# A change to a kernel

A Trainium2 kernel in raw Bass. Each change is traced through the code before it is run; then its result is given, and at the end why.

## The inputs

From the reference program:

~~~python
kernel_name = 'mk_rec_standalone_d1_rec_r8_3d0e9f'
_drawn_inputs = setup_inputs
def setup_inputs(seed: int=0):
    np.random.seed(seed)
    _w = jnp.asarray
    def _rec_inputs():
        import jax
        import jax.numpy as jnp
        _rk = jax.random.key(seed)
        r_inputs = -0.000520686 + 1.00062 * jax.random.normal(jax.random.fold_in(_rk, 1), (512, 256), jnp.float32)
        return r_inputs
    r_inputs = _rec_inputs()
    def _L0_rec_setup():
        import jax, jax.numpy as jnp
        import numpy as np
        NUM_FIELDS = 32
        EMBED_DIM = 64
        CIN_UNITS = [128, 128, 128]
        BATCH = 1024
        key = jax.random.key(seed)
        ks = jax.random.split(key, 9)
        inputs = jax.random.normal(ks[0], (BATCH, NUM_FIELDS * EMBED_DIM), dtype=jnp.float32)
        W1 = jax.random.normal(ks[1], (CIN_UNITS[0], NUM_FIELDS * NUM_FIELDS), dtype=jnp.float32) * 0.02
        b1 = jax.random.normal(ks[2], (CIN_UNITS[0],), dtype=jnp.float32) * 0.02
        W2 = jax.random.normal(ks[3], (CIN_UNITS[1], NUM_FIELDS * CIN_UNITS[0]), dtype=jnp.float32) * 0.02
        b2 = jax.random.normal(ks[4], (CIN_UNITS[1],), dtype=jnp.float32) * 0.02
        W3 = jax.random.normal(ks[5], (CIN_UNITS[2], NUM_FIELDS * CIN_UNITS[1]), dtype=jnp.float32) * 0.02
        b3 = jax.random.normal(ks[6], (CIN_UNITS[2],), dtype=jnp.float32) * 0.02
        fc_W = jax.random.normal(ks[7], (1, sum(CIN_UNITS)), dtype=jnp.float32) * 0.02
        fc_b = jax.random.normal(ks[8], (1,), dtype=jnp.float32) * 0.02
        return {'inputs': inputs, 'W1': W1, 'b1': b1, 'W2': W2, 'b2': b2, 'W3': W3, 'b3': b3, 'fc_W': fc_W, 'fc_b': fc_b}
    _L0_rec_all = _L0_rec_setup()
    _L0_rec_in = {k: v for k, v in _L0_rec_all.items() if k in ('W1', 'b1', 'W2', 'b2', 'W3', 'b3', 'fc_W', 'fc_b')}
    del _L0_rec_all
    return {'r_inputs': r_inputs, 'L0_rec_W1': _L0_rec_in['W1'], 'L0_rec_b1': _L0_rec_in['b1'], 'L0_rec_W2': _L0_rec_in['W2'], 'L0_rec_b2': _L0_rec_in['b2'], 'L0_rec_W3': _L0_rec_in['W3'], 'L0_rec_b3': _L0_rec_in['b3'], 'L0_rec_fc_W': _L0_rec_in['fc_W'], 'L0_rec_fc_b': _L0_rec_in['fc_b']}
def setup_inputs(seed=0):
    import zlib
    import numpy as np
    out = dict(_drawn_inputs(seed))
    spreads = {}
    factors = {}
    for name, (base, spread) in spreads.items():
        noise = np.random.default_rng([zlib.crc32(name.encode()), seed]).standard_normal(out[name].shape)
        drawn = base * np.exp(spread * noise) if base else spread * noise
        out[name] = jnp.asarray(drawn.astype(out[name].dtype))
    for name, factor in factors.items():
        out[name] = (out[name] * factor).astype(out[name].dtype)
    return out
~~~

## The kernel

This version passes the check below. Parts that the changes do not touch are left out, as marked.

~~~python
from contextlib import ExitStack
import concourse.bass as bass
from concourse import mybir
P = 128
B = 64
H = 32
D = 64
M = 128
COLS = B * D
N = 512
CHUNKS = COLS // N
J = 4
TILES = 4
HALF = H // 2
HALVES = 2
PER_HALF = TILES // HALVES
PAIRED = 4
EVEN, LIN = TILES, TILES + 2
W_PARTS, A_PARTS = TILES + 2, TILES + 3
TERM_HI, TERM_LO, TERM_HI2, TERMS = 0, 32, 64, 96
PICKED = 6
X_BUFS = 4
ROUNDS, FIELDS = 4, 4
EXT = H + HALF
FC2_COL = EXT - 1
V_COLS = 64
def cin_kernel(nc, x, xl, xr, w1, w2, w3, vecs, fc_b, out):
    f32 = mybir.dt.float32
    f32r = mybir.dt.float32r
    ALU = mybir.AluOpType
    ACT = mybir.ActivationFunctionType
    AX = mybir.AxisListType
    scratch = nc.dram_tensor("a_by_fields", (EXT * EXT, M), f32, kind="Internal").ap()
    ctx = ExitStack()
    with ctx:
        def sb(name, shape, dt=f32):
            return ctx.enter_context(nc.sbuf_tensor(name, shape, dt))
        def pb(name, shape):
            return ctx.enter_context(nc.psum_tensor(name, shape, f32))
        def sem(name):
            return ctx.enter_context(nc.semaphore(name))
        early = ExitStack()
        def early_sb(name, shape, dt=f32):
            return early.enter_context(nc.sbuf_tensor(name, shape, dt))
# ... lines 45 to 48 left out
        w1_sb = early_sb("w1_sb", [P, 2, W_PARTS, M])
# ... lines 50 to 55 left out
        x16 = early_sb("x16", [P, 2, N])
        z16_hi = early_sb("z16_hi", [P, N], f32r)
        z16_lo = early_sb("z16_lo", [P, N], f32r)
        at_sb = early_sb("at_sb", [P, ROUNDS, N])
        early.close()
        feat = sb("feat", [P, CHUNKS, 2, TILES, N], f32r)
        x1 = sb("x1", [P, CHUNKS, N])
        xs = sb("xs", [P, CHUNKS, N], f32r)
        zz = sb("zz", [TERMS, PAIRED, N], f32r)
# ... lines 65 to 83 left out
        z_ps = pb("z_ps", [P, 2, PER_HALF, N])
        x1_ps = [pb("x1_ps0", [P, N]), pb("x1_ps1", [P, N])]
        a_ps = pb("a_ps", [P, 2, N])
        vt_ps = a_ps[:, 0, 0:M]
        v_ps = a_ps[:, 1, 0:P]
        q_ps = a_ps[:, 1, N - 1:N]
        y_ps = x1_ps[0][0:1, 0:B]
        x_here = [sem(f"x_here{i}") for i in range(X_BUFS)]
        r_here = [sem(f"r_here{i}") for i in range(2)]
        vec_in, w1_in, x16_in, xp_in = sem("vec_in"), sem("w1_in"), sem("x16_in"), sem("xp_in")
        w3_in = [sem(f"w3_in{i}") for i in range(4)]
        w2_in = [sem(f"w2_in{i}") for i in range(ROUNDS)]
        zz_ready, zz_saved, w1_rest_in, out_done = sem("zz_ready"), sem("zz_saved"), sem("w1_rest_in"), sem("out_done")
        a_out, f_main_in, f_rest_in = sem("a_out"), sem("f_main_in"), sem("f_rest_in")
        xs_hi, xs_lo, picked = sem("xs_hi"), sem("xs_lo"), sem("picked")
        z_done, hi_done = sem("z_done"), sem("hi_done")
        lo_done = [sem("lo_done_a"), sem("lo_done_b")]
        z16_done, hi16_done, lo16_done, xsum_done = sem("z16_done"), sem("hi16_done"), sem("lo16_done"), sem("xsum_done")
        pick32_done, pick_done = sem("pick32_done"), sem("pick_done")
        ident_done, ones_done, window_done = sem("ident_done"), sem("ones_done"), sem("window_done")
        spread_done = sem("spread_done")
        zeros_done, fcb_in = sem("zeros_done"), sem("fcb_in")
        fc2_done, b23_done = sem("fc2_done"), sem("b23_done")
        w_sum, w_hi_done, w_lo_done = sem("w_sum"), sem("w_hi_done"), sem("w_lo_done")
        f_sum, a_hi_done, a_lo_done = sem("f_sum"), sem("a_hi_done"), sem("a_lo_done")
        vt_ready, vt_saved, v_ready, v_saved = sem("vt_ready"), sem("vt_saved"), sem("v_ready"), sem("v_saved")
        q_ready, q_saved, a_ready, a_saved = sem("q_ready"), sem("q_saved"), sem("a_ready"), sem("a_saved")
        x1_ready, x1_saved = sem("x1_ready"), sem("x1_saved")
        b_ready, prod_done, acc_done = sem("b_ready"), sem("prod_done"), sem("acc_done")
        last_done = sem("last_done")
        total_done, y_ready, y_done = sem("total_done"), sem("y_ready"), sem("y_done")
        ZEROS, A_OUT, F_MAIN, F_REST = 4, 16 * 12, 16 * 2 * J, 16 * 5
        def of_half(half):
            return slice(half * PER_HALF, (half + 1) * PER_HALF)
        def count(c, half):
            return HALVES * c + half + 1
        def features_free(engine, c):
            if c == 4:
                engine.wait_ge(vt_ready, 1)
            if c == 5:
                engine.wait_ge(a_ready, ROUNDS)
            if c == 6:
                engine.wait_ge(a_lo_done, 2)
                engine.wait_ge(w_lo_done, 2)
                engine.wait_ge(v_ready, 1)
                engine.wait_ge(zz_ready, 2)
            if c == 7:
                engine.wait_ge(xsum_done, 4)
                engine.wait_ge(a_out, A_OUT)
        def field_bank(c, half):
            return z_ps[:, (c + half) % 2, :, :]
        def z_of(c, half):
            if half == 0:
                return field_bank(c, 0)
            if c < PICKED:
                return r_in[:, 1, of_half(c % 2), :]
            return r_in[:, c % 2, of_half(1), :]
        block = ctx.enter_context(nc.Block())
        @block.sync
        def _(sp):
            def load_x(c):
                if c >= X_BUFS:
                    sp.wait_ge(z_done, count(c - X_BUFS, 1))
                    sp.wait_ge(xs_lo, c - X_BUFS + 1)
                sp.dma_start(x_in[:, c % X_BUFS, :], xl[:, c * N:(c + 1) * N]).then_inc(x_here[c % X_BUFS], 16)
            def load_right(c):
                if c % 2 == 0:
                    sp.wait_ge(spread_done, 3)
                else:
                    sp.wait_ge(hi_done, count(PICKED - 1, 1))
                    sp.wait_ge(lo_done[1], PICKED)
                sp.dma_start(r_in[:, c % 2, :, :], xr[c]).then_inc(r_here[c % 2], 16)
            def load_w3(i):
                part = slice(i * 2 * M, (i + 1) * 2 * M)
                sp.dma_start(w3_sb[:, :, :].rearrange("q (g i) o -> q g (i o)", g=4)[:, :, part],
                             w3.rearrange("q (g io) -> q g io", g=4)[:, :, part]).then_inc(w3_in[i], 16)
            def load_w2(t):
                part = slice(t * N, (t + 1) * N)
                sp.dma_start(w2_sb[:, :].rearrange("o (g n) -> o g n", g=2)[:, :, part],
                             w2.rearrange("o (g n) -> o g n", g=2)[:, :, part]).then_inc(w2_in[t], 16)
            def store_a(rows, g, t, left):
                sp.dma_start(bass.AP(scratch.tensor, (left + FIELDS * t) * M, [[EXT * M, rows], [1, FIELDS * M]]),
                             at_sb[64 * g:64 * g + rows, t, :]).then_inc(a_out, 16)
            load_x(0)
            sp.dma_start(w1_sb[:, :, 0:TILES, :], w1[:, :, 0:TILES, :]).then_inc(w1_in, 16)
            load_x(1)
            load_w3(0)
            load_w3(1)
            load_x(2)
            load_w3(2)
            load_w3(3)
            load_x(3)
            load_w2(0)
            load_w2(1)
            load_x(4)
            load_w2(2)
            load_w2(3)
            sp.dma_start(w1_sb[:, :, EVEN:, :], w1[:, :, EVEN:, :]).then_inc(w1_rest_in, 16)
            load_x(5)
            load_x(6)
            for t in range(ROUNDS):
                sp.wait_ge(a_saved, t + 1)
                store_a(EXT, 0, t, 0)
                store_a(EXT, 1, t, HALF)
                store_a(H, 0, t, H)
            sp.wait_ge(zeros_done, ZEROS)
            sp.wait_ge(a_out, A_OUT)
            for j in range(J):
                sp.dma_start(f1[H * j:H * j + H, 0:TILES, :], bass.AP(
                    scratch.tensor, EXT * TILES * j * M, [[(EXT + 1) * M, H], [EXT * M, TILES], [1, M]])).then_inc(f_main_in, 16)
            for e in range(2):
                for f, first in ((f1, HALF * EXT), (f2, HALF)):
                    sp.dma_start(f[e:TERMS:2, EVEN + e, :], bass.AP(
                        scratch.tensor, first * M, [[0, 3], [(EXT + 1) * M, HALF], [1, M]])).then_inc(f_rest_in, 16)
            sp.dma_start(f1[0:TERMS, LIN, :], bass.AP(
                scratch.tensor, FC2_COL * EXT * M, [[0, 3], [M, H], [1, M]])).then_inc(f_rest_in, 16)
            load_right(PICKED)
            sp.wait_ge(lo16_done, 1)
            sp.dma_start(x16[:, :, :].rearrange("p g n -> p (g n)"),
                         x.rearrange("h (c n) -> (h c) n", c=4)).then_inc(xp_in, 16)
            load_x(7)
            load_right(PICKED + 1)
            sp.dma_start(fcb_sb[:, :], fc_b).then_inc(fcb_in, 16)
            sp.wait_ge(y_done, 1)
            sp.dma_start(out, y_sb[:, :]).then_inc(out_done, 16)
            sp.wait_ge(out_done, 16)
        @block.gpsimd
        def _(pool):
            def split_x(c):
                pool.wait_ge(x_here[c % X_BUFS], 16 * (c // X_BUFS + 1))
                pool.wait_ge(xs_hi, c + 1)
                rows = slice(TERM_LO, TERM_LO + H)
                nc.gpsimd.tensor_tensor(xs[rows, c, :], x_in[rows, c % X_BUFS, :], xs[rows, c, :].bitcast(f32),
                                        ALU.subtract).then_inc(xs_lo, 1)
            def lo(c):
                features_free(pool, c)
                pool.wait_ge(hi_done, count(c, 1))
                nc.gpsimd.tensor_tensor(feat[:, c, 1, of_half(1), :], z_of(c, 1),
                                        feat[:, c, 0, of_half(1), :].bitcast(f32), ALU.subtract).then_inc(lo_done[1], 1)
            def gather(c):
                pool.wait_ge(prod_done, c + 1)
                if c > 1:
                    pool.wait_ge(acc_done, c - 1)
                nc.gpsimd.tensor_tensor(x1[:, 0, :], x1[:, 0, :], x1[:, c, :], ALU.add).then_inc(acc_done, 1)
# ... lines 228 to 246 left out
            nc.gpsimd.affine_select(out=twice, in_=twice, compare_op=ALU.not_equal, fill=1.0, base=0,
                                    pattern=[[-1, PAIRED], [0, 2], [-PAIRED, H]],
                                    channel_multiplier=1).then_inc(spread_done, 1)
            pool.wait_ge(spread_done, 2)
            nc.gpsimd.tensor_copy(spread[:, :, :].rearrange("p t c -> p (t c)"), r_in[:, 0, 0, :]).then_inc(spread_done, 1)
            pool.wait_ge(vec_in, 16)
            pool.wait_ge(zeros_done, 2)
            nc.gpsimd.tensor_copy(window[:, H - 1:H], vec[:, 5:6]).then_inc(window_done, 1)
            nc.gpsimd.tensor_copy(v_st[:, FC2_COL:FC2_COL + 1], vec[:, 4:5]).then_inc(fc2_done, 1)
            nc.gpsimd.tensor_scalar(b23[:, :], vec[:, 1:3], float(D), 0.0, ALU.mult, ALU.add).then_inc(b23_done, 1)
            pool.wait_ge(x16_in, 16)
            nc.gpsimd.tensor_tensor(x16[:, 0, :], x16[:, 0, :], x16[:, 1, :], ALU.mult).then_inc(z16_done, 1)
            pool.wait_ge(z16_done, 1)
            split_x(1)
            pool.wait_ge(hi16_done, 1)
            pool.wait_ge(xs_lo, 2)
            nc.gpsimd.tensor_tensor(z16_lo[:, :], x16[:, 0, :], z16_hi[:, :].bitcast(f32),
                                    ALU.subtract).then_inc(lo16_done, 1)
            pool.wait_ge(lo16_done, 1)
            split_x(2)
            pool.wait_ge(xs_lo, 3)
            lo(0)
            pool.wait_ge(lo_done[1], 1)
            split_x(3)
            pool.wait_ge(xs_lo, 4)
            lo(1)
            pool.wait_ge(lo_done[1], 2)
            split_x(4)
            pool.wait_ge(xs_lo, 5)
            lo(2)
            pool.wait_ge(w1_rest_in, 16)
            nc.gpsimd.tensor_tensor(w1_sb[:, 0, EVEN:, :], w1_sb[:, 0, EVEN:, :], w1_sb[:, 1, EVEN:, :],
                                    ALU.add).then_inc(w_sum, 1)
            pool.wait_ge(w_sum, 2)
            split_x(5)
            pool.wait_ge(xs_lo, 6)
            lo(3)
            lo(4)
            lo(5)
            pool.wait_ge(lo_done[1], 6)
            split_x(6)
            pool.wait_ge(xp_in, 16)
            pool.wait_ge(xs_lo, 7)
            xp = x16[:, :, :].rearrange("p g (d b) -> p (g d) b", b=B)
            left, steps = D // 8, 0
            while left:
# ... lines 293 to 295 left out
                nc.gpsimd.tensor_tensor(dst, xp[:, 0:left, :], xp[:, left:2 * left, :],
                                        ALU.add).then_inc(xsum_done, 1)
                left, steps = left // 2, steps + 1
            lo(6)
# ... lines 300 to 307 left out
        def _(act):
            def copy(dst, src):
                return nc.scalar.activation(dst, src, ACT.Copy)
            def split_x(c):
                act.wait_ge(x_here[c % X_BUFS], 16 * (c // X_BUFS + 1))
                copy(xs[:, c, :], x_in[:, c % X_BUFS, :]).then_inc(xs_hi, 1)
            def hi(c, half):
                if half == 0:
                    features_free(act, c)
                act.wait_ge(z_done, count(c, half))
                copy(feat[:, c, 0, of_half(half), :], z_of(c, half)).then_inc(hi_done, 1)
            def save_x1(c):
                act.wait_ge(x1_ready, c + 1)
                nc.scalar.activation(x1[:, c, :], x1_ps[c % 2][:, :], ACT.Identity,
                                     bias=vec[:, 0:1]).then_inc(x1_saved, 1)
            def save_a(t):
                act.wait_ge(a_ready, t + 1)
                copy(at_sb[:, t, :], a_ps[:, t % 2, :]).then_inc(a_saved, 1)
            def save_zz(i):
                act.wait_ge(zz_ready, i + 1)
                copy(zz[:, 2 * i:2 * i + 2, :], a_ps[0:TERMS, :, :]).then_inc(zz_saved, 1)
            act.dma_start(x16[:, :, :], bass.AP(x.tensor, 0, [[N, P], [HALF * COLS, 2], [1, N]])).then_inc(x16_in, 16)
            act.dma_start(vec[:, :], vecs).then_inc(vec_in, 16)
            act.wait_ge(pick32_done, 4)
            shifted = bass.AP(pick32[:, :].tensor, 0, [list(pick32[:, :].ap[0]), [1, TILES], [TILES, J], [1, H]])
            copy(pick[:, :, :].rearrange("p k (j h) -> p k j h", j=J), shifted).then_inc(pick_done, 1)
            split_x(0)
            act.wait_ge(w_sum, 1)
            copy(w1_hi[:, 0:TILES, :], w1_sb[:, 0, 0:TILES, :]).then_inc(w_hi_done, 1)
            split_x(1)
            act.wait_ge(z16_done, 1)
            copy(z16_hi[:, :], x16[:, 0, :]).then_inc(hi16_done, 1)
            hi(0, 0)
            hi(0, 1)
            split_x(2)
            save_zz(0)
            hi(1, 0)
            split_x(3)
            hi(1, 1)
            act.wait_ge(vt_ready, 1)
            copy(vt_sb[:, :], vt_ps).then_inc(vt_saved, 1)
            act.wait_ge(v_ready, 1)
            act.wait_ge(zeros_done, 2)
            v_by_field = v_ps.rearrange("o (g c) -> o g c", g=4)[:, :, 0:8]
            copy(v_st[:, 0:H].rearrange("o (g c) -> o g c", g=4), v_by_field).then_inc(v_saved, 1)
            copy(v_st[:, H:H + 8], v_by_field[:, 0, :]).then_inc(v_saved, 1)
            copy(v_st[:, H + 8:H + 15], v_by_field[:, 1, 0:7]).then_inc(v_saved, 1)
            hi(2, 0)
            split_x(4)
            hi(2, 1)
            save_a(0)
            save_a(1)
            hi(3, 0)
            save_a(2)
            save_a(3)
            hi(3, 1)
            act.wait_ge(w_sum, 2)
            copy(w1_hi[:, EVEN:, :], w1_sb[:, 0, EVEN:, :]).then_inc(w_hi_done, 1)
            split_x(5)
            hi(4, 0)
            hi(4, 1)
            act.wait_ge(vec_in, 16)
            save_x1(0)
            save_x1(1)
            act.wait_ge(zeros_done, ZEROS)
            act.wait_ge(a_out, A_OUT)
            for j in range(J):
                k = 1 if j == 0 else 0
                act.dma_start(f2[H * j:H * j + H, k:TILES, :], bass.AP(
                    scratch.tensor, (TILES * j + k) * M, [[(EXT + 1) * M, H], [1, (TILES - k) * M]])).then_inc(f_main_in, 16)
            hi(5, 0)
            hi(5, 1)
            save_zz(1)
            act.wait_ge(v_saved, 1)
            copy(v_rep[:, :, :], v_st[:, 0:H].rearrange("o (h r) -> o h r", r=1).to_broadcast(
                [P, H, 4])).then_inc(v_saved, 1)
            save_x1(2)
            act.wait_ge(f_sum, 1)
            copy(a_hi[:, 0:TILES, :], f1[:, 0:TILES, :]).then_inc(a_hi_done, 1)
            save_x1(3)
            act.wait_ge(f_sum, 2)
            copy(a_hi[0:TERMS, TILES:, :], f1[0:TERMS, TILES:, :]).then_inc(a_hi_done, 1)
            split_x(6)
            save_x1(4)
            act.wait_ge(q_ready, 1)
            copy(q_sb[:, :], q_ps).then_inc(q_saved, 1)
            hi(6, 0)
            hi(6, 1)
            split_x(7)
            hi(7, 0)
# ... lines 398 to 402 left out
        def _(dve):
            def mult(c, half):
                tiles = of_half(half)
                dve.wait_ge(x_here[c % X_BUFS], 16 * (c // X_BUFS + 1))
                if c < PICKED:
                    dve.wait_ge(picked, count(c, half))
                    right = field_bank(c, half)
                    if half == 1 and c >= 2:
                        dve.wait_ge(hi_done, count(c - 2, 1))
                        dve.wait_ge(lo_done[1], c - 1)
                else:
                    dve.wait_ge(r_here[c % 2], 16)
                    right = r_in[:, c % 2, tiles, :]
                    if half == 0:
                        dve.wait_ge(z_done, count(c - 1, 1))
                        dve.wait_ge(lo_done[0], c - 1)
                left = x_in[:, c % X_BUFS, :].rearrange("p (k n) -> p k n", k=1).to_broadcast([P, PER_HALF, N])
                nc.vector.tensor_tensor(z_of(c, half), left, right, ALU.mult).then_inc(z_done, 1)
            def lo(c):
                features_free(dve, c)
                dve.wait_ge(z_done, count(c, 0))
                dve.wait_ge(hi_done, count(c, 0))
                nc.vector.tensor_tensor(feat[:, c, 1, of_half(0), :], z_of(c, 0),
                                        feat[:, c, 0, of_half(0), :].bitcast(f32), ALU.subtract).then_inc(lo_done[0], 1)
            def chunk(c):
                mult(c, 0)
                mult(c, 1)
                lo(c)
            def main_lo(whole, main_hi, main_lo, done):
                nc.vector.tensor_tensor(main_lo[:, :, :], whole[:, 0:TILES, :], main_hi[:, 0:TILES, :].bitcast(f32),
                                        ALU.subtract).then_inc(done, 1)
            def rest_lo(whole, main_hi, done):
                rows = slice(TERM_HI2, TERMS)
                nc.vector.tensor_tensor(main_hi[rows, EVEN:, :], whole[rows, EVEN:, :],
                                        main_hi[rows, EVEN:, :].bitcast(f32), ALU.subtract).then_inc(done, 1)
            def product(c):
                dve.wait_ge(x1_saved, c + 1)
                dve.wait_ge(b_ready, c + 1)
                nc.vector.scalar_tensor_tensor(out=x1[:, c, :], in0=a_ps[:, c % 2, :], scalar=vec[:, 3:4],
                                               in1=x1[:, c, :], op0=ALU.add, op1=ALU.mult).then_inc(prod_done, 1)
            dve.wait_ge(x_here[0], 16)
            dve.wait_ge(xs_hi, 1)
            rows = slice(TERM_LO, TERM_LO + H)
            nc.vector.tensor_tensor(xs[rows, 0, :], x_in[rows, 0, :], xs[rows, 0, :].bitcast(f32),
                                    ALU.subtract).then_inc(xs_lo, 1)
            dve.wait_ge(w1_in, 16)
            nc.vector.tensor_tensor(w1_sb[:, 0, 0:TILES, :], w1_sb[:, 0, 0:TILES, :], w1_sb[:, 1, 0:TILES, :],
                                    ALU.add).then_inc(w_sum, 1)
            mult(0, 0)
            dve.wait_ge(w_hi_done, 1)
            main_lo(w1_sb[:, 0, :, :], w1_hi, w1_lo, w_lo_done)
            mult(0, 1)
            lo(0)
            chunk(1)
            chunk(2)
            chunk(3)
            mult(4, 0)
            mult(4, 1)
            dve.wait_ge(w_hi_done, 2)
            rest_lo(w1_sb[:, 0, :, :], w1_hi, w_lo_done)
            lo(4)
            chunk(5)
            dve.wait_ge(f_main_in, F_MAIN)
            nc.vector.tensor_tensor(f1[:, 0:TILES, :], f1[:, 0:TILES, :], f2[:, 0:TILES, :], ALU.add).then_inc(f_sum, 1)
            dve.wait_ge(f_rest_in, F_REST)
            nc.vector.tensor_tensor(f1[0:TERMS, EVEN:LIN, :], f1[0:TERMS, EVEN:LIN, :], f2[0:TERMS, EVEN:, :],
                                    ALU.add).then_inc(f_sum, 1)
            dve.wait_ge(f_sum, 1)
            dve.wait_ge(a_hi_done, 1)
            main_lo(f1, a_hi, a_lo, a_lo_done)
            dve.wait_ge(f_sum, 2)
            dve.wait_ge(a_hi_done, 2)
            rest_lo(f1, a_hi, a_lo_done)
            chunk(6)
            product(0)
            product(1)
            chunk(7)
            for c in range(2, CHUNKS - 1):
                product(c)
            dve.wait_ge(acc_done, CHUNKS - 2)
            nc.vector.tensor_reduce(total[:, :], x1[:, 0, :].rearrange("p (d b) -> p b d", b=B),
                                    axis=AX.X, op=ALU.add).then_inc(total_done, 1)
            dve.wait_ge(x1_saved, CHUNKS)
            dve.wait_ge(b_ready, CHUNKS)
            for half in range(HALVES):
                cols = slice(half * N // 2, (half + 1) * N // 2)
                nc.vector.scalar_tensor_tensor(out=x1[:, CHUNKS - 1, cols], in0=a_ps[:, (CHUNKS - 1) % 2, cols],
                                               scalar=vec[:, 3:4], in1=x1[:, CHUNKS - 1, cols], op0=ALU.add,
                                               op1=ALU.mult).then_inc(last_done, 1)
            dve.wait_ge(y_ready, 1)
            dve.wait_ge(fcb_in, 16)
            nc.vector.tensor_scalar(y_sb[:, :], y_ps, fcb_sb[:, 0:1], 0.0, ALU.add, ALU.add).then_inc(y_done, 1)
        @block.tensor
        def _(pe):
            def pick_right(c, half):
                pe.wait_ge(xs_lo, c + 1)
                if c >= 1 and half == 0:
                    pe.wait_ge(z_done, count(c - 1, 1))
                if c >= 1 and half == 1:
                    pe.wait_ge(lo_done[0], c)
                for k in range(PER_HALF):
                    last = nc.tensor.matmul(field_bank(c, half)[:, k, :], pick[:, half * PER_HALF + k, :], xs[:, c, :],
                                            start=True, stop=True)
                last.then_inc(picked, 1)
            def terms(bank, c, half, weights, part, start=False):
                for k in range(half * PER_HALF, (half + 1) * PER_HALF):
                    nc.tensor.matmul(bank, weights[:, k, :], feat[:, c, part, k, :],
                                     start=(start and k == 0), stop=False)
            def x1_hi(c, half):
                if c >= 2 and half == 0:
                    pe.wait_ge(x1_saved, c - 1)
                pe.wait_ge(w_hi_done, 1)
                pe.wait_ge(hi_done, count(c, half))
                terms(x1_ps[c % 2][:, :], c, half, w1_hi, 0, start=(half == 0))
                pe.wait_ge(w_lo_done, 1)
                terms(x1_ps[c % 2][:, :], c, half, w1_lo, 0)
            def x1_lo(c, half):
                pe.wait_ge(lo_done[half], c + 1)
                terms(x1_ps[c % 2][:, :], c, half, w1_hi, 1)
            def x1_tail(c):
                pe.wait_ge(zz_saved, c % PAIRED // 2 + 1)
                pe.wait_ge(w_hi_done, 2)
                pe.wait_ge(w_lo_done, 2)
                nc.tensor.matmul(x1_ps[c % 2][:, :], w1_hi[0:TERMS, EVEN + c // PAIRED, :], zz[:, c % PAIRED, :],
                                 start=False, stop=True).then_inc(x1_ready, 1)
            def x1_product(c):
                for half in range(HALVES):
                    x1_hi(c, half)
                    x1_lo(c, half)
                x1_tail(c)
            def a_product(c):
# ... lines 534 to 545 left out
                for half in range(HALVES):
                    terms(bank, c, half, a_lo, 0)
                pe.wait_ge(xs_lo, c + 1)
                pe.wait_ge(a_lo_done, 2)
                nc.tensor.matmul(bank, a_hi[0:TERMS, LIN, :], xs[0:TERMS, c, :], start=False, stop=False)
                nc.tensor.matmul(bank, a_hi[0:TERMS, EVEN + c // PAIRED, :], zz[:, c % PAIRED, :],
                                 start=False, stop=True).then_inc(b_ready, 1)
            def v_part(n):
                if n == 0:
                    pe.wait_ge(window_done, 1)
                    pe.wait_ge(zz_saved, 1)
                pe.wait_ge(w3_in[n], 16)
                for i in range(2 * n, 2 * n + 2):
                    for g in range(4):
                        last = nc.tensor.matmul(vt_ps[32 * g:32 * g + 32, :], window[:, H - 1 - i:2 * H - 1 - i],
                                                w3_sb[:, 8 * g + i, :], start=(i == 0), stop=(i == 7))
                if n == 3:
                    last.then_inc(vt_ready, 1)
            def spread16(i):
                if i == 0:
                    pe.wait_ge(spread_done, 3)
                    pe.wait_ge(lo16_done, 1)
                else:
                    pe.wait_ge(a_saved, ROUNDS)
                for t in range(2):
                    rows = a_ps[0:TERMS, t, :]
                    nc.tensor.matmul(rows, spread[:, 2 * i + t, 0:TERMS], z16_hi[:, :], start=True, stop=False)
                    last = nc.tensor.matmul(rows, spread[:, 2 * i + t, H:H + TERMS], z16_lo[:, :], start=False, stop=True)
                last.then_inc(zz_ready, 1)
            def a_round(t):
                pe.wait_ge(w2_in[t], 16)
                if t == 0:
                    pe.wait_ge(v_saved, 3)
                    pe.wait_ge(fc2_done, 1)
                if t >= 2:
                    pe.wait_ge(a_saved, t - 1)
                for g in range(2):
                    first = HALF * M * g + N * t
                    last = nc.tensor.matmul(a_ps[64 * g:64 * g + 64, t % 2, :], v_st[:, :],
                                            w2_sb[:, first:first + N], start=True, stop=True)
                last.then_inc(a_ready, 1)
            pe.wait_ge(pick_done, 1)
            pick_right(0, 0)
            pick_right(0, 1)
            x1_hi(0, 0)
            pick_right(1, 0)
            pick_right(1, 1)
            spread16(0)
            x1_lo(0, 0)
            v_part(0)
            v_part(1)
            v_part(2)
            pick_right(2, 0)
            v_part(3)
            pick_right(2, 1)
            pe.wait_ge(ident_done, 2)
            pe.wait_ge(vt_saved, 1)
            nc.tensor.transpose(v_ps, vt_sb[:, :], ident[:, :]).then_inc(v_ready, 1)
            x1_hi(0, 1)
            a_round(0)
            pick_right(3, 0)
            a_round(1)
            pick_right(3, 1)
            a_round(2)
            a_round(3)
            pick_right(4, 0)
            x1_lo(0, 1)
            pick_right(4, 1)
            x1_hi(1, 0)
            x1_lo(1, 0)
            x1_hi(1, 1)
            pick_right(5, 0)
            x1_lo(1, 1)
            x1_tail(0)
            x1_tail(1)
            pick_right(5, 1)
            spread16(1)
            x1_product(2)
            x1_product(3)
            x1_product(4)
            pe.wait_ge(v_saved, 4)
            pe.wait_ge(zz_saved, 2)
            nc.tensor.matmul(q_ps, v_rep[:, :, :].rearrange("p h r -> p (h r)"), vec[:, 1:2],
                             start=True, stop=True).then_inc(q_ready, 1)
            a_product(0)
            a_product(1)
# ... lines 632 to 655 left out
def fields():
    left = [[h for j in range(J) for h in range(H)] for k in range(TILES)]
    right = [[(h + TILES * j + k) % H for j in range(J) for h in range(H)] for k in range(TILES)]
    for e in range(2):
        rows = [p // 2 % HALF if p < TERMS and p % 2 == e else None for p in range(P)]
        left.append(rows)
        right.append([None if h is None else h + HALF for h in rows])
    return left, right
def kernel(**inputs):
# ... lines 665 to 669 left out
    left, right = fields()
    w1_in = np.asarray(inputs["L0_rec_W1"]).reshape(M, H, H)
    w1 = np.zeros((P, 2, W_PARTS, M), np.float32)
# ... lines 673 to 691 left out
    args = [nc.dram_tensor(n, a.shape, _mybir.dt.from_np(a.dtype), kind="ExternalInput").ap()
            for n, a in arrays.items()]
    args.append(nc.dram_tensor("y", (1, B), _mybir.dt.float32, kind="ExternalOutput").ap())
# ... lines 695 to 698 left out
~~~

## The check

Each version is built for the chip and then run in the instruction-level simulator with its race detector on. The run must end, and the outputs must be finite and agree with the reference within bounds. A version can fail by a data race, a semaphore race, a deadlock, NaN or inf, wrong values, a read of memory that it has not written, or a refusal by the build. The simulator fills memory that was never written with NaN and refuses most reads of bytes that still belong to an earlier tile.

## Change 1, to the kernel above

~~~diff
--- before.py
+++ after.py
@@ -18,7 +18,7 @@
 EVEN, LIN = TILES, TILES + 2
 W_PARTS, A_PARTS = TILES + 2, TILES + 3
 TERM_HI, TERM_LO, TERM_HI2, TERMS = 0, 32, 64, 96
-PICKED = 6
+PICKED = 4
 X_BUFS = 4
 ROUNDS, FIELDS = 4, 4
 EXT = H + HALF
@@ -58,6 +58,7 @@
         z16_lo = early_sb("z16_lo", [P, N], f32r)
         at_sb = early_sb("at_sb", [P, ROUNDS, N])
         early.close()
+        blank = at_sb[:, 1, :].bitcast(mybir.dt.bfloat16)
         feat = sb("feat", [P, CHUNKS, 2, TILES, N], f32r)
         x1 = sb("x1", [P, CHUNKS, N])
         xs = sb("xs", [P, CHUNKS, N], f32r)
@@ -84,8 +85,8 @@
         z_ps = pb("z_ps", [P, 2, PER_HALF, N])
         x1_ps = [pb("x1_ps0", [P, N]), pb("x1_ps1", [P, N])]
         a_ps = pb("a_ps", [P, 2, N])
-        vt_ps = a_ps[:, 0, 0:M]
-        v_ps = a_ps[:, 1, 0:P]
+        vt_ps = x1_ps[1][:, 0:M]
+        v_ps = x1_ps[1][:, M:M + P]
         q_ps = a_ps[:, 1, N - 1:N]
         y_ps = x1_ps[0][0:1, 0:B]
         x_here = [sem(f"x_here{i}") for i in range(X_BUFS)]
@@ -101,7 +102,7 @@
         z16_done, hi16_done, lo16_done, xsum_done = sem("z16_done"), sem("hi16_done"), sem("lo16_done"), sem("xsum_done")
         pick32_done, pick_done = sem("pick32_done"), sem("pick_done")
         ident_done, ones_done, window_done = sem("ident_done"), sem("ones_done"), sem("window_done")
-        spread_done = sem("spread_done")
+        spread_done, blank_done = sem("spread_done"), sem("blank_done")
         zeros_done, fcb_in = sem("zeros_done"), sem("fcb_in")
         fc2_done, b23_done = sem("fc2_done"), sem("b23_done")
         w_sum, w_hi_done, w_lo_done = sem("w_sum"), sem("w_hi_done"), sem("w_lo_done")
@@ -112,7 +113,7 @@
         b_ready, prod_done, acc_done = sem("b_ready"), sem("prod_done"), sem("acc_done")
         last_done = sem("last_done")
         total_done, y_ready, y_done = sem("total_done"), sem("y_ready"), sem("y_done")
-        ZEROS, A_OUT, F_MAIN, F_REST = 4, 16 * 12, 16 * 2 * J, 16 * 5
+        ZEROS, A_OUT, F_MAIN, F_REST = 4, 16 * 8, 16 * 2 * J, 16 * 5
         def of_half(half):
             return slice(half * PER_HALF, (half + 1) * PER_HALF)
         def count(c, half):
@@ -138,6 +139,10 @@
             if c < PICKED:
                 return r_in[:, 1, of_half(c % 2), :]
             return r_in[:, c % 2, of_half(1), :]
+        def store_a(engine, rows, g, t, rounds, left):
+            engine.wait_ge(a_saved, t + rounds)
+            engine.dma_start(bass.AP(scratch.tensor, (left + FIELDS * t) * M, [[EXT * M, rows], [1, rounds * FIELDS * M]]),
+                             at_sb[64 * g:64 * g + rows, t:t + rounds, :]).then_inc(a_out, 16)
         block = ctx.enter_context(nc.Block())
         @block.sync
         def _(sp):
@@ -147,11 +152,11 @@
                     sp.wait_ge(xs_lo, c - X_BUFS + 1)
                 sp.dma_start(x_in[:, c % X_BUFS, :], xl[:, c * N:(c + 1) * N]).then_inc(x_here[c % X_BUFS], 16)
             def load_right(c):
-                if c % 2 == 0:
+                if c == PICKED:
                     sp.wait_ge(spread_done, 3)
                 else:
-                    sp.wait_ge(hi_done, count(PICKED - 1, 1))
-                    sp.wait_ge(lo_done[1], PICKED)
+                    sp.wait_ge(hi_done, count(max(c - 2, PICKED - 1), 1))
+                    sp.wait_ge(lo_done[1], max(c - 1, PICKED))
                 sp.dma_start(r_in[:, c % 2, :, :], xr[c]).then_inc(r_here[c % 2], 16)
             def load_w3(i):
                 part = slice(i * 2 * M, (i + 1) * 2 * M)
@@ -161,9 +166,6 @@
                 part = slice(t * N, (t + 1) * N)
                 sp.dma_start(w2_sb[:, :].rearrange("o (g n) -> o g n", g=2)[:, :, part],
                              w2.rearrange("o (g n) -> o g n", g=2)[:, :, part]).then_inc(w2_in[t], 16)
-            def store_a(rows, g, t, left):
-                sp.dma_start(bass.AP(scratch.tensor, (left + FIELDS * t) * M, [[EXT * M, rows], [1, FIELDS * M]]),
-                             at_sb[64 * g:64 * g + rows, t, :]).then_inc(a_out, 16)
             load_x(0)
             sp.dma_start(w1_sb[:, :, 0:TILES, :], w1[:, :, 0:TILES, :]).then_inc(w1_in, 16)
             load_x(1)
@@ -173,19 +175,20 @@
             load_w3(2)
             load_w3(3)
             load_x(3)
-            load_w2(0)
-            load_w2(1)
+            for t in range(ROUNDS):
+                load_w2(t)
+            sp.dma_start(x16[:, :, :], bass.AP(x.tensor, 0, [[N, P], [HALF * COLS, 2], [1, N]])).then_inc(x16_in, 16)
+            sp.dma_start(w1_sb[:, :, EVEN:, :], w1[:, :, EVEN:, :]).then_inc(w1_rest_in, 16)
             load_x(4)
-            load_w2(2)
-            load_w2(3)
-            sp.dma_start(w1_sb[:, :, EVEN:, :], w1[:, :, EVEN:, :]).then_inc(w1_rest_in, 16)
+            load_right(4)
             load_x(5)
+            store_a(sp, EXT, 0, 0, 2, 0)
+            store_a(sp, EXT, 1, 0, 2, HALF)
+            store_a(sp, H, 0, 0, 2, H)
+            for t in range(2, ROUNDS):
+                store_a(sp, EXT, 0, t, 1, 0)
+                store_a(sp, EXT, 1, t, 1, HALF)
             load_x(6)
-            for t in range(ROUNDS):
-                sp.wait_ge(a_saved, t + 1)
-                store_a(EXT, 0, t, 0)
-                store_a(EXT, 1, t, HALF)
-                store_a(H, 0, t, H)
             sp.wait_ge(zeros_done, ZEROS)
             sp.wait_ge(a_out, A_OUT)
             for j in range(J):
@@ -197,12 +200,13 @@
                         scratch.tensor, first * M, [[0, 3], [(EXT + 1) * M, HALF], [1, M]])).then_inc(f_rest_in, 16)
             sp.dma_start(f1[0:TERMS, LIN, :], bass.AP(
                 scratch.tensor, FC2_COL * EXT * M, [[0, 3], [M, H], [1, M]])).then_inc(f_rest_in, 16)
-            load_right(PICKED)
+            load_right(5)
+            load_x(7)
             sp.wait_ge(lo16_done, 1)
             sp.dma_start(x16[:, :, :].rearrange("p g n -> p (g n)"),
                          x.rearrange("h (c n) -> (h c) n", c=4)).then_inc(xp_in, 16)
-            load_x(7)
-            load_right(PICKED + 1)
+            load_right(6)
+            load_right(7)
             sp.dma_start(fcb_sb[:, :], fc_b).then_inc(fcb_in, 16)
             sp.wait_ge(y_done, 1)
             sp.dma_start(out, y_sb[:, :]).then_inc(out_done, 16)
@@ -254,15 +258,12 @@
             nc.gpsimd.tensor_copy(window[:, H - 1:H], vec[:, 5:6]).then_inc(window_done, 1)
             nc.gpsimd.tensor_copy(v_st[:, FC2_COL:FC2_COL + 1], vec[:, 4:5]).then_inc(fc2_done, 1)
             nc.gpsimd.tensor_scalar(b23[:, :], vec[:, 1:3], float(D), 0.0, ALU.mult, ALU.add).then_inc(b23_done, 1)
-            pool.wait_ge(x16_in, 16)
-            nc.gpsimd.tensor_tensor(x16[:, 0, :], x16[:, 0, :], x16[:, 1, :], ALU.mult).then_inc(z16_done, 1)
-            pool.wait_ge(z16_done, 1)
+            pool.wait_ge(w1_in, 16)
+            nc.gpsimd.tensor_tensor(w1_sb[:, 0, 0:TILES, :], w1_sb[:, 0, 0:TILES, :], w1_sb[:, 1, 0:TILES, :],
+                                    ALU.add).then_inc(w_sum, 1)
+            pool.wait_ge(w_sum, 1)
             split_x(1)
-            pool.wait_ge(hi16_done, 1)
             pool.wait_ge(xs_lo, 2)
-            nc.gpsimd.tensor_tensor(z16_lo[:, :], x16[:, 0, :], z16_hi[:, :].bitcast(f32),
-                                    ALU.subtract).then_inc(lo16_done, 1)
-            pool.wait_ge(lo16_done, 1)
             split_x(2)
             pool.wait_ge(xs_lo, 3)
             lo(0)
@@ -270,19 +271,27 @@
             split_x(3)
             pool.wait_ge(xs_lo, 4)
             lo(1)
+            pool.wait_ge(x16_in, 16)
             pool.wait_ge(lo_done[1], 2)
-            split_x(4)
-            pool.wait_ge(xs_lo, 5)
-            lo(2)
+            nc.gpsimd.tensor_tensor(x16[:, 0, :], x16[:, 0, :], x16[:, 1, :], ALU.mult).then_inc(z16_done, 1)
             pool.wait_ge(w1_rest_in, 16)
             nc.gpsimd.tensor_tensor(w1_sb[:, 0, EVEN:, :], w1_sb[:, 0, EVEN:, :], w1_sb[:, 1, EVEN:, :],
                                     ALU.add).then_inc(w_sum, 1)
+            pool.wait_ge(z16_done, 1)
+            pool.wait_ge(hi16_done, 1)
+            nc.gpsimd.tensor_tensor(z16_lo[:, :], x16[:, 0, :], z16_hi[:, :].bitcast(f32),
+                                    ALU.subtract).then_inc(lo16_done, 1)
+            lo(2)
+            lo(3)
+            pool.wait_ge(f_sum, 1)
+            lo(4)
             pool.wait_ge(w_sum, 2)
+            pool.wait_ge(lo16_done, 1)
+            pool.wait_ge(lo_done[1], 5)
+            split_x(4)
             split_x(5)
+            lo(5)
             pool.wait_ge(xs_lo, 6)
-            lo(3)
-            lo(4)
-            lo(5)
             pool.wait_ge(lo_done[1], 6)
             split_x(6)
             pool.wait_ge(xp_in, 16)
@@ -326,21 +335,17 @@
             def save_zz(i):
                 act.wait_ge(zz_ready, i + 1)
                 copy(zz[:, 2 * i:2 * i + 2, :], a_ps[0:TERMS, :, :]).then_inc(zz_saved, 1)
-            act.dma_start(x16[:, :, :], bass.AP(x.tensor, 0, [[N, P], [HALF * COLS, 2], [1, N]])).then_inc(x16_in, 16)
             act.dma_start(vec[:, :], vecs).then_inc(vec_in, 16)
             act.wait_ge(pick32_done, 4)
             shifted = bass.AP(pick32[:, :].tensor, 0, [list(pick32[:, :].ap[0]), [1, TILES], [TILES, J], [1, H]])
             copy(pick[:, :, :].rearrange("p k (j h) -> p k j h", j=J), shifted).then_inc(pick_done, 1)
             split_x(0)
+            split_x(1)
             act.wait_ge(w_sum, 1)
             copy(w1_hi[:, 0:TILES, :], w1_sb[:, 0, 0:TILES, :]).then_inc(w_hi_done, 1)
-            split_x(1)
-            act.wait_ge(z16_done, 1)
-            copy(z16_hi[:, :], x16[:, 0, :]).then_inc(hi16_done, 1)
             hi(0, 0)
             hi(0, 1)
             split_x(2)
-            save_zz(0)
             hi(1, 0)
             split_x(3)
             hi(1, 1)
@@ -353,19 +358,19 @@
             copy(v_st[:, H:H + 8], v_by_field[:, 0, :]).then_inc(v_saved, 1)
             copy(v_st[:, H + 8:H + 15], v_by_field[:, 1, 0:7]).then_inc(v_saved, 1)
             hi(2, 0)
-            split_x(4)
             hi(2, 1)
             save_a(0)
             save_a(1)
             hi(3, 0)
             save_a(2)
+            act.wait_ge(z16_done, 1)
+            copy(z16_hi[:, :], x16[:, 0, :]).then_inc(hi16_done, 1)
             save_a(3)
+            store_a(act, H, 0, 2, 2, H)
             hi(3, 1)
             act.wait_ge(w_sum, 2)
             copy(w1_hi[:, EVEN:, :], w1_sb[:, 0, EVEN:, :]).then_inc(w_hi_done, 1)
-            split_x(5)
-            hi(4, 0)
-            hi(4, 1)
+            save_zz(0)
             act.wait_ge(vec_in, 16)
             save_x1(0)
             save_x1(1)
@@ -375,22 +380,26 @@
                 k = 1 if j == 0 else 0
                 act.dma_start(f2[H * j:H * j + H, k:TILES, :], bass.AP(
                     scratch.tensor, (TILES * j + k) * M, [[(EXT + 1) * M, H], [1, (TILES - k) * M]])).then_inc(f_main_in, 16)
-            hi(5, 0)
-            hi(5, 1)
             save_zz(1)
+            hi(4, 0)
+            hi(4, 1)
+            save_x1(2)
             act.wait_ge(v_saved, 1)
             copy(v_rep[:, :, :], v_st[:, 0:H].rearrange("o (h r) -> o h r", r=1).to_broadcast(
                 [P, H, 4])).then_inc(v_saved, 1)
-            save_x1(2)
             act.wait_ge(f_sum, 1)
             copy(a_hi[:, 0:TILES, :], f1[:, 0:TILES, :]).then_inc(a_hi_done, 1)
             save_x1(3)
             act.wait_ge(f_sum, 2)
             copy(a_hi[0:TERMS, TILES:, :], f1[0:TERMS, TILES:, :]).then_inc(a_hi_done, 1)
-            split_x(6)
             save_x1(4)
             act.wait_ge(q_ready, 1)
             copy(q_sb[:, :], q_ps).then_inc(q_saved, 1)
+            split_x(4)
+            hi(5, 0)
+            hi(5, 1)
+            split_x(5)
+            split_x(6)
             hi(6, 0)
             hi(6, 1)
             split_x(7)
@@ -411,7 +420,7 @@
                         dve.wait_ge(hi_done, count(c - 2, 1))
                         dve.wait_ge(lo_done[1], c - 1)
                 else:
-                    dve.wait_ge(r_here[c % 2], 16)
+                    dve.wait_ge(r_here[c % 2], 16 * ((c - PICKED) // 2 + 1))
                     right = r_in[:, c % 2, tiles, :]
                     if half == 0:
                         dve.wait_ge(z_done, count(c - 1, 1))
@@ -440,28 +449,23 @@
                 dve.wait_ge(b_ready, c + 1)
                 nc.vector.scalar_tensor_tensor(out=x1[:, c, :], in0=a_ps[:, c % 2, :], scalar=vec[:, 3:4],
                                                in1=x1[:, c, :], op0=ALU.add, op1=ALU.mult).then_inc(prod_done, 1)
+            nc.vector.memset(blank[:, 0:N], 0.0).then_inc(blank_done, 1)
             dve.wait_ge(x_here[0], 16)
             dve.wait_ge(xs_hi, 1)
             rows = slice(TERM_LO, TERM_LO + H)
             nc.vector.tensor_tensor(xs[rows, 0, :], x_in[rows, 0, :], xs[rows, 0, :].bitcast(f32),
                                     ALU.subtract).then_inc(xs_lo, 1)
-            dve.wait_ge(w1_in, 16)
-            nc.vector.tensor_tensor(w1_sb[:, 0, 0:TILES, :], w1_sb[:, 0, 0:TILES, :], w1_sb[:, 1, 0:TILES, :],
-                                    ALU.add).then_inc(w_sum, 1)
             mult(0, 0)
+            mult(0, 1)
+            lo(0)
             dve.wait_ge(w_hi_done, 1)
             main_lo(w1_sb[:, 0, :, :], w1_hi, w1_lo, w_lo_done)
-            mult(0, 1)
-            lo(0)
             chunk(1)
             chunk(2)
             chunk(3)
-            mult(4, 0)
-            mult(4, 1)
             dve.wait_ge(w_hi_done, 2)
             rest_lo(w1_sb[:, 0, :, :], w1_hi, w_lo_done)
-            lo(4)
-            chunk(5)
+            chunk(4)
             dve.wait_ge(f_main_in, F_MAIN)
             nc.vector.tensor_tensor(f1[:, 0:TILES, :], f1[:, 0:TILES, :], f2[:, 0:TILES, :], ALU.add).then_inc(f_sum, 1)
             dve.wait_ge(f_rest_in, F_REST)
@@ -473,6 +477,7 @@
             dve.wait_ge(f_sum, 2)
             dve.wait_ge(a_hi_done, 2)
             rest_lo(f1, a_hi, a_lo_done)
+            chunk(5)
             chunk(6)
             product(0)
             product(1)
@@ -494,6 +499,9 @@
             nc.vector.tensor_scalar(y_sb[:, :], y_ps, fcb_sb[:, 0:1], 0.0, ALU.add, ALU.add).then_inc(y_done, 1)
         @block.tensor
         def _(pe):
+            def keep_clock(times):
+                for _ in range(times):
+                    nc.tensor.matmul(x1_ps[1][:, :], blank[:, 0:M], blank[:, 0:N], start=True, stop=True)
             def pick_right(c, half):
                 pe.wait_ge(xs_lo, c + 1)
                 if c >= 1 and half == 0:
@@ -509,6 +517,8 @@
                     nc.tensor.matmul(bank, weights[:, k, :], feat[:, c, part, k, :],
                                      start=(start and k == 0), stop=False)
             def x1_hi(c, half):
+                if c == 1 and half == 0:
+                    pe.wait_ge(v_saved, 3)
                 if c >= 2 and half == 0:
                     pe.wait_ge(x1_saved, c - 1)
                 pe.wait_ge(w_hi_done, 1)
@@ -553,7 +563,6 @@
             def v_part(n):
                 if n == 0:
                     pe.wait_ge(window_done, 1)
-                    pe.wait_ge(zz_saved, 1)
                 pe.wait_ge(w3_in[n], 16)
                 for i in range(2 * n, 2 * n + 2):
                     for g in range(4):
@@ -565,8 +574,9 @@
                 if i == 0:
                     pe.wait_ge(spread_done, 3)
                     pe.wait_ge(lo16_done, 1)
+                    pe.wait_ge(a_saved, ROUNDS)
                 else:
-                    pe.wait_ge(a_saved, ROUNDS)
+                    pe.wait_ge(zz_saved, 1)
                 for t in range(2):
                     rows = a_ps[0:TERMS, t, :]
                     nc.tensor.matmul(rows, spread[:, 2 * i + t, 0:TERMS], z16_hi[:, :], start=True, stop=False)
@@ -584,41 +594,40 @@
                     last = nc.tensor.matmul(a_ps[64 * g:64 * g + 64, t % 2, :], v_st[:, :],
                                             w2_sb[:, first:first + N], start=True, stop=True)
                 last.then_inc(a_ready, 1)
+            pe.wait_ge(blank_done, 1)
+            keep_clock(11)
             pe.wait_ge(pick_done, 1)
             pick_right(0, 0)
             pick_right(0, 1)
+            keep_clock(9)
             x1_hi(0, 0)
             pick_right(1, 0)
             pick_right(1, 1)
-            spread16(0)
             x1_lo(0, 0)
             v_part(0)
+            x1_hi(0, 1)
             v_part(1)
+            pick_right(2, 0)
             v_part(2)
-            pick_right(2, 0)
+            x1_lo(0, 1)
+            pick_right(2, 1)
             v_part(3)
-            pick_right(2, 1)
             pe.wait_ge(ident_done, 2)
             pe.wait_ge(vt_saved, 1)
             nc.tensor.transpose(v_ps, vt_sb[:, :], ident[:, :]).then_inc(v_ready, 1)
-            x1_hi(0, 1)
+            pick_right(3, 0)
             a_round(0)
-            pick_right(3, 0)
             a_round(1)
+            x1_hi(1, 0)
+            x1_lo(1, 0)
             pick_right(3, 1)
             a_round(2)
+            x1_hi(1, 1)
             a_round(3)
-            pick_right(4, 0)
-            x1_lo(0, 1)
-            pick_right(4, 1)
-            x1_hi(1, 0)
-            x1_lo(1, 0)
-            x1_hi(1, 1)
-            pick_right(5, 0)
             x1_lo(1, 1)
+            spread16(0)
             x1_tail(0)
             x1_tail(1)
-            pick_right(5, 1)
             spread16(1)
             x1_product(2)
             x1_product(3)
~~~

### Trace

1. The diff, in order.
 - `PICKED` 6→4 alters `mult`, `z_of`, `load_right` and the `r_in` slots.
 - `blank` is a bf16 view of `at_sb[:, 1, :]`. `vt_ps`/`v_ps` move from `a_ps` to `x1_ps[1]`. `blank_done` is new and `A_OUT` is 16*8.
 - `store_a` takes an engine and a round count, `load_right` waits change, and the SP order changes.
 - Pool takes over the first w1 sum, and z16 moves later.
 - ACT loses the x16 load, runs `split_x(1)` before `w_sum`, and moves `save_zz(0)`, `split_x(4)`, `split_x(5)` and `hi(5)`.
 - DVE gains a memset, loses the w1 sum, and moves chunks 4 and 5.
 - PE gains `keep_clock` and new waits in `x1_hi` and `spread16`, loses one in `v_part`, and is reordered.

2. `blank`: who writes it before it is read? DVE runs `memset(blank[:, 0:N])`, 512 bf16, inc `blank_done`. PE waits for 1 and reads columns 0:128 and 0:512, all written. `save_a(1)` overwrites those bytes after `a_ready` 2, which PE raises after its `keep_clock` matmuls; the Trainium skill's TensorE page says matmuls complete in program order. Closed by `act.wait_ge(a_ready, t + 1)`.

3. PSUM `x1_ps[1]`: 11 then 9 dummy matmuls write it with start, then `v_part` uses columns 0:128 with `start=(i == 0)` in each quadrant. No other engine reads the bank until `vt_ready`. The transpose to 128:256 waits `vt_saved` 1. `x1_hi(1, 0)` now waits `v_saved` 3, so ACT's three reads of `v_ps` are over. Columns and banks hold.

4. `a_ps`: `a_round(0)` no longer shares with vt/v. `spread16(0)` writes both banks after `a_saved` 4, and `spread16(1)` after `zz_saved` 1. The q matmul still waits `zz_saved` 2. `a_product` is partly left out and not judged.

5. `a_out`: SP issues three two-round stores and 2*2 single ones, 7; ACT issues one, 8 in all, 128 = `A_OUT`. Each store waits `a_saved` t+rounds (2, 3, 4, and 4 on ACT). Both waits on `a_out` take the full total, so mixed issuers do not matter.

6. `r_in`: chunks 0–3 put second-half products in slot 1.
 - `load_right(4)` fills slot 0 after `spread_done` 3.
 - `load_right(5)` waits `hi_done` 8 and `lo_done[1]` 4, the last readers of slot 1.
 - `load_right(6)` waits 10 and 5, and `load_right(7)` waits 12 and 6.
 - `mult` waits `r_here` 16, 16, 32, 32 for c = 4..7, and the second load of each slot follows its predecessor's readers.

7. Could the order lock? PE reaches `spread16(0)` needing `lo16_done`. Pool gets there after `lo(1)`, `w1_rest_in` and `hi16_done`, which ACT gives after `save_a(2)`, and PE's `a_round(2)` comes earlier than `spread16(0)`. Pool's `lo(4)` waits `f_sum` 1, raised by DVE after `chunk(4)`, whose `lo(4)` needs only `hi(4, 0)`. ACT's `save_x1(4)` needs pool's `lo(4)`, already released by then. No cycle appears among printed lines.

8. w1 sum: both `w_sum` increments are now Pool's, the second after `w_sum` 1 on that queue. ACT waits 1 and 2, and DVE's `main_lo`/`rest_lo` wait `w_hi_done` 1 and 2, after ACT. The bytes are ordered.

9. The removed DVE sum carried an order. `xs_lo` has two incrementing engines: DVE for chunk 0 and Pool for chunks 1 on. Which increment meets `pe.wait_ge(xs_lo, c + 1)` with c = 0? Before the change, DVE raised `xs_lo`, then `w_sum` 1; ACT ran `act.wait_ge(w_sum, 1)` before its `split_x(1)`, which raises `xs_hi` to 2; Pool's `split_x(1)` waits `xs_hi` 2. So Pool's increment came after DVE's.

10. After the change ACT runs `split_x(0)` and `split_x(1)` in succession, waiting only on `x_here[0]` and `x_here[1]`. Pool waits `w1_in` 16, its own `w_sum` 1, `x_here[1]` 16 and `xs_hi` 2. None comes from DVE's chunk-0 subtraction, which waits `x_here[0]` and `xs_hi` 1. DVE's and Pool's increments are thus unordered.

11. Does something else order PE? Before `pick_right(0, 0)`, PE waits `blank_done` 1 and `pick_done` 1. `blank_done` is raised by DVE's memset, before the subtraction, so it does not cover it. With DVE late, Pool can take `xs_lo` from 0 to 1, and PE would read `xs[:, 0, :]` whose TERM_LO rows DVE has not rewritten. In likely timing DVE is first, because Pool also waits for the w1 load; timing is not an order. Could Pool's left-out lines wait on DVE's subtraction? The diff leaves them as they were, and no printed line shows such a wait.

12. Other waits on `xs_lo`: Pool's wait for 2 needs both increments, hence safe. Its `split_x(2)` needs ACT's `split_x(2)`, after `hi(0, 0)`, after DVE's `mult(0, 0)`, so it is ordered. SP's `load_x(4)` waits `z_done` 2 first, which DVE raises after its subtraction. Only PE's wait for 1 is exposed.

13. `x16`: SP's reload waits `lo16_done`, after Pool's and ACT's reads of it. `z16_hi` is read by `spread16`, and `features_free` at c = 6 holds `zz_ready` 2. `at_sb` bytes under later features are held by `a_out` 128.

14. Weighing: storage, counts and liveness hold in the printed lines. The one fault is that the increments of `xs_lo` by DVE and by Pool lost the order that `w_sum` gave, so PE's first wait for 1 can be met by either. Values would probably still come out right in the simulated timing. The forecast is that the race detector reports a semaphore race on `xs_lo` at `pick_right(0, 0)`, with a data race on `xs` chunk 0 as the second way it might be named.

Verdict before the run: it fails with a semaphore race (chance of passing: 17 in 100).

### Result

The version failed with a semaphore race.

~~~text
SemaphoreRace: Pool (I-163) increments semaphore 126:xs_lo from 1 to 2 and is not ordered after PE (I-530)'s wait for it >= 1, which can be met by DVE (I-377) (incremented it to 1) and also by this update: on hardware the wait may pass after either.
~~~

## Trying a fix

Steps 9 to 11 found this. The message's PE (I-530) is `pe.wait_ge(xs_lo, c + 1)` at c = 0, DVE (I-377) the chunk-0 subtraction, Pool (I-163) `split_x(1)`. A repair must order Pool's increment after DVE's; a Pool wait does so directly, keeping ACT's order and Pool's w1 sum.

~~~diff
--- before.py
+++ after.py
@@ -263,4 +263,5 @@
                                     ALU.add).then_inc(w_sum, 1)
             pool.wait_ge(w_sum, 1)
+            pool.wait_ge(xs_lo, 1)
             split_x(1)
             pool.wait_ge(xs_lo, 2)
~~~

Only DVE can meet Pool's new wait for 1, so every Pool increment of `xs_lo` follows the increment that PE's first wait counts. No deadlock should follow: DVE needs only `x_here[0]` and ACT's `split_x(0)`, while Pool already waits for ACT's `split_x(1)`. No count or space changes. The other printed multi-engine counters, `a_out` and `f_main_in`, are awaited at full totals. The remaining risk is a hidden fault in the large reorder or the left-out lines. Chance of passing: 85 in 100.

The patched version failed with a data race.

~~~text
RaceCondition: Serialization hazard (Pool instruction with Q7 core 0 reading SBUF partitions 32-47 then Pool instruction with Q7 core 2 reading SBUF partitions 32-47): the earlier instruction is Pool instruction #36 and engine Pool is only synchronized with Pool instructions through #34 when the current instruction issues; two Q7 cores both reading, or both writing, the same 16 SBUF partitions at the same time can corrupt data and hang the Pool engine (seen on trn2 hardware). Make the Pool engine wait for the earlier instruction's completion before it issues the current one.
Earlier instruction:
I-203 :  PL TensorTensor wait:S[xs_hi]>=6 out=[dt.float32r@xs_set+133632:[[4096, 32], [1, 512]]] in=[dt.float32@x_in_set+66048:[[2048, 32], [1, 512]], dt.float32@xs_set+133632:[[4096, 32], [1, 512]]] op=AluOpType.subtract  update:S[xs_lo]++1
Current instruction:
[cut]
~~~

### A second try, on top of the first

The `xs_lo` race is gone; the fault that it hid now shows. The message is cut before the current instruction. I-203, Pool #36, is `split_x(5)`: its wait is `xs_hi` 6 and it reads 32 rows from `TERM_LO`, so Q7 core 0 reads partitions 32-47. Next comes `lo(5)` over all 128 partitions, where core 2 reads 32-47. The last completion known is `lo(4)`, #34, through `lo_done[1]` 5; `split_x(4)` is #35. `hi_done` orders ACT, not Pool. Change 1 placed `lo(5)` before the kept `pool.wait_ge(xs_lo, 6)`, which formerly separated `split_x(5)` from `lo(3)`. A repair must wait for `split_x(5)` before `lo(5)`, so that wait moves up one line. Every other printed switch between narrow and full-width Pool reads has its wait.

~~~diff
--- before.py
+++ after.py
@@ -292,6 +292,6 @@
             split_x(4)
             split_x(5)
+            pool.wait_ge(xs_lo, 6)
             lo(5)
-            pool.wait_ge(xs_lo, 6)
             pool.wait_ge(lo_done[1], 6)
             split_x(6)
~~~

Count 6 on `xs_lo` is one DVE increment plus five from Pool, so it proves both `split_x(4)` and `split_x(5)` complete before `lo(5)` issues. All six updates precede the wait, so it cannot lock. `lo_done[1]` 6 still separates `lo(5)` from `split_x(6)`. No storage or total changes. A further hidden fault may lie in the later Pool work, the features that reuse early storage, or the left-out lines, but the printed waits look sufficient. Chance of passing: 84 in 100.

The patched version passed the check.

The last run confirms the two waits together. The first patch's run had shown that the wait for 1 alone ends the semaphore race. The patch was not run on a chip.

It cures both faults. Pool's `split_x(1)` can no longer precede DVE's chunk-0 subtraction, and no core starts `lo(5)` while another is still in `split_x(5)`. The rest of change 1 stays. The first try's "A repair must order Pool's increment after DVE's" is too strict: by the rule below, ordering it after the waits for 1 would also do. That the current instruction was `lo(5)` is inferred from the printed order.

## Why change 1 failed

The first rule: where the waiting engine does not already know the count reached, an increment that a `wait_ge` did not count, but that could meet it in place of one it counted, is safe only when ordered after that wait or after the increments that the wait counted. Before the change, DVE's queue order from `xs_lo` to `w_sum`, and ACT's `act.wait_ge(w_sum, 1)` ahead of its `split_x(1)`, gave the second kind of order.

The second rule, from the data race message: Pool must wait for an instruction's completion before issuing another in which a different Q7 core reads the same 16 partitions that the first one reads, or writes the same that it writes. Cores are counted from the operand's start partition. The wait for 6 on `xs_lo` used to stand directly behind `split_x(5)`.

A chip could be harmed (not run). The Trainium skill's architecture page says engines run in parallel and synchronize only through semaphores. Were DVE late and Pool's increment first, PE could multiply chunk 0's `xs` with rows 32 to 63 still holding ACT's copy instead of the remainder. By its message, the second fault can corrupt data and hang the Pool engine.

The trace in hindsight. The forecast was right about the first failure. Steps 9 and 10 decided it: the removed DVE sum and the moved `split_x(1)` carried the order.

The trace missed the second fault. Step 14's "The one fault" is false: the change also let `lo(5)` follow `split_x(5)` with no wait for its completion. Step 7 looked at Pool's order for locks and did not compare the partitions of neighbouring instructions.

Step 5 is false at "Both waits on `a_out`": `features_free` at c = 7 waits on it too, also for the full total. Step 7's "whose `lo(4)` needs only `hi(4, 0)`" is short: DVE's `lo(4)` also waits `vt_ready` 1 and `z_done` 9, but `hi(4, 0)` itself waits for both.

Step 12's "PE's wait for 1" stands for two exposed waits: both `pick_right(0, 0)` and `pick_right(0, 1)` wait for 1. SP's wait for 1 in `load_x(4)` lacked the same order, though its `z_done` wait made it harmless. Pool's new wait for 1 orders all of these.

Step 11 leaned on left-out Pool lines; the first message settles that they give no order. Step 13 assumes how the early buffers lie under `feat`, whose addresses are not printed.

To carry over. When work moves between engines in a kernel where two engines raise one semaphore, check whether a removed increment, or a wait that some work now runs ahead of, was what kept the second engine's increment after the first engine's. When Pool work is reordered, check also that a completion wait still separates instructions, next to each other or not, that put different Q7 cores on the same partitions.
